# A change to a kernel

A Trainium2 kernel in Tile for eight cores. Each change is traced through the code before it is run; then its result is given, and at the end why.

## The inputs

From the reference program:

~~~python
kernel_name = 'mk_seq_preln_d1_jaxref_r8_8ba3ef'
~~~

The reference program's inputs, by name, type and shape, before any split over the cores:

~~~text
L0_attn_x: bfloat16 [4, 1024, 128]
L0_attn_Wq: bfloat16 [128, 128]
L0_attn_bq: bfloat16 [128]
L0_attn_Wk: bfloat16 [128, 128]
L0_attn_bk: bfloat16 [128]
L0_attn_Wv: bfloat16 [128, 128]
L0_attn_bv: bfloat16 [128]
L0_attn_Wo: bfloat16 [128, 128]
L0_attn_bo: bfloat16 [128]
L0_ffn_Wg: bfloat16 [128, 8]
L0_ffn_Ws1: bfloat16 [128, 256]
L0_ffn_Ws3: bfloat16 [128, 256]
L0_ffn_Ws2: bfloat16 [256, 128]
L0_ffn_We1: bfloat16 [8, 128, 256]
L0_ffn_We3: bfloat16 [8, 128, 256]
L0_ffn_We2: bfloat16 [8, 256, 128]
~~~

## The kernel

This version passes the check below.

~~~python
from contextlib import ExitStack
import ml_dtypes
import numpy as np
from concourse import bass, mybir
BF = mybir.dt.bfloat16
FH = mybir.dt.float16
F32 = mybir.dt.float32
ACT = mybir.ActivationFunctionType
ALU = mybir.AluOpType
ENG = mybir.EngineType
EPS = 1e-5
H, NS = 16, 4
MASKED = -60000.0
SCALE = 1.0 / float(np.sqrt(8.0))
def input_shard_spec():
    return {"L0_attn_x": (("core_a", "core_b"), None, None)}
def kernel(tc, ins, outs):
    nc = tc.nc
    out = outs[0]
    x = ins["L0_attn_x"]
    pid = nc.partition_id()
    par = nc.snap(pid & 1)
    k = np.arange(128)[:, None]
    i = np.arange(64)[None, :]
    masks = np.stack([np.where(k <= 2 * i + p, 0.0, MASKED) for p in range(2)], 0).astype(np.float16)
    mask_d = nc.inline_tensor(masks, name="causal_masks")
    hm = np.zeros((128, H, 128), np.float16)
    for h in range(H):
        hm[8 * h : 8 * h + 8, h, :] = 1.0
    hm_d = nc.inline_tensor(hm, name="head_masks")
    id_d = nc.inline_tensor(np.eye(128, dtype=ml_dtypes.bfloat16), name="ident")
    idh_d = nc.inline_tensor(np.eye(128, dtype=np.float16), name="ident_h")
    sel = np.zeros((8, 8, 128), np.float16)
    for e in range(8):
        sel[e, e, :] = 1.0
    sel_d = nc.inline_tensor(sel, name="expert_sel")
    with ExitStack() as st:
        cp = st.enter_context(tc.sbuf_pool(name="const", bufs=1))
        wk = st.enter_context(tc.sbuf_pool(name="work", bufs=2))
        pp = st.enter_context(tc.sbuf_pool(name="probs", bufs=8))
        sm = st.enter_context(tc.sbuf_pool(name="small", bufs=4))
        ff = st.enter_context(tc.sbuf_pool(name="ffn", bufs=4))
        psS = st.enter_context(tc.psum_pool(name="psS", bufs=2))
        psA = st.enter_context(tc.psum_pool(name="psA", bufs=1))
        psH = st.enter_context(tc.psum_pool(name="psH", bufs=2))
        x_sb = cp.tile([128, 8, 128], BF, name="x_sb")
        xv = x[0].rearrange("(s p) d -> p s d", p=128)
        ident = cp.tile([128, 128], BF, name="ident_sb")
        wraw = cp.tile([128, 4, 128], BF, name="wraw")
        bqk = cp.tile([128, 2], BF, name="bqk")
        hmask = cp.tile([128, H, 128], FH, name="hmask")
        bvo = cp.tile([128, 2, 128], BF, name="bvo")
        cmask = cp.tile([128, 64], FH, name="cmask")
        idh = cp.tile([128, 128], FH, name="idh")
        xq = cp.tile([128, NS, 128], BF, name="xq")
        wg = cp.tile([128, 8], BF, name="wg")
        esel = cp.tile([8, 8, 128], FH, name="esel")
        w1 = cp.tile([128, 9, 256], BF, name="w1")
        w3 = cp.tile([128, 9, 256], BF, name="w3")
        w2 = cp.tile([128, 9, 2, 128], BF, name="w2")
        def attn_in(nm):
            return ins["L0_attn_" + nm]
        def ffn_in(nm):
            return ins["L0_ffn_" + nm]
        nc.sync.dma_start(out=x_sb[:, 0:2, :], in_=xv[:, 0:2, :])
        nc.scalar.dma_start(out=ident[:], in_=id_d[:, :])
        nc.sync.dma_start(out=wraw[:, 0, :], in_=attn_in("Wq")[:, :])
        nc.scalar.dma_start(out=wraw[:, 1, :], in_=attn_in("Wk")[:, :])
        nc.sync.dma_start(out=idh[:], in_=idh_d[:, :])
        nc.sync.dma_start(out=bqk[:, 0:1], in_=attn_in("bq")[:, None])
        nc.sync.dma_start(out=bqk[:, 1:2], in_=attn_in("bk")[:, None])
        nc.sync.dma_start(out=hmask[:, 0:8, :], in_=hm_d[:, 0:8, :])
        nc.sync.dma_start(out=wraw[:, 2, :], in_=attn_in("Wv")[:, :])
        nc.sync.dma_start(out=bvo[:, 0, :], in_=attn_in("bv")[None, :].to_broadcast([128, 128]))
        nc.sync.dma_start(out=hmask[:, 8:16, :], in_=hm_d[:, 8:16, :])
        nc.sync.dma_start(out=x_sb[:, 2:8, :], in_=xv[:, 2:8, :])
        nc.sync.dma_start(out=wraw[:, 3, :], in_=attn_in("Wo")[:, :])
        nc.sync.dma_start(out=bvo[:, 1, :], in_=attn_in("bo")[None, :].to_broadcast([128, 128]))
        nc.gpsimd.dma_start(out=cmask[:], in_=mask_d[bass.ds(par, 1), :, :].rearrange("o k i -> (o k) i"))
        nc.gpsimd.dma_start(
            out=xq[:], in_=x[0].rearrange("(j p t) d -> p j t d", p=128, t=2)[:, :, bass.ds(par, 1), :].rearrange("p j t d -> p j (t d)")
        )
        nc.sync.dma_start(out=wg[:], in_=ffn_in("Wg")[:, :])
        nc.sync.dma_start(out=esel[:], in_=sel_d[:, :, :])
        nc.sync.dma_start(out=w1[:, 8, :], in_=ffn_in("Ws1")[:, :])
        nc.sync.dma_start(out=w3[:, 8, :], in_=ffn_in("Ws3")[:, :])
        nc.sync.dma_start(out=w2[:, 8], in_=ffn_in("Ws2").rearrange("(c f) d -> f c d", f=128))
        nc.sync.dma_start(out=w1[:, 0:8, :], in_=ffn_in("We1").rearrange("e d f -> d e f"))
        nc.sync.dma_start(out=w3[:, 0:8, :], in_=ffn_in("We3").rearrange("e d f -> d e f"))
        for c in range(2):
            nc.sync.dma_start(out=w2[:, 0:8, c, :], in_=ffn_in("We2").rearrange("e (c f) d -> c f e d", f=128)[c])
        nhalf = cp.tile([128, 8], F32, name="nhalf")
        vaug = cp.tile([128, 8, H, 9], BF, name="vaug")
        bqkf = cp.tile([128, 2], F32, name="bqkf")
        idf = cp.tile([128, 128], F32, name="idf")
        wT = cp.tile([128, 3, 128], BF, name="wT")
        woT = cp.tile([128, 128], F32, name="woT")
        epst = cp.tile([128, 1], F32, name="epst")
        xn = cp.tile([128, 8, 128], FH, name="xn")
        xT = cp.tile([128, 8, 128], FH, name="xT")
        kT = cp.tile([128, 8, 128], FH, name="kT")
        qm = [cp.tile([128, H, 128], FH, name=f"qm{j}") for j in range(NS)]
        mv = cp.tile([128, 8, 2], F32, name="mv")
        rstd = cp.tile([128, 8], F32, name="rstd")
        xb = cp.tile([128, NS, 128], F32, name="xb")
        osb = [cp.tile([128, 128], BF, name=f"osb{j}") for j in range(NS)]
        every = [cp.tile([128, 8, 128], BF, name=f"every{j}") for j in range(NS)]
        xTq = xT[:].rearrange("p s t -> p (s t)").rearrange("p (j i t) -> p j i t", j=NS, t=2)
        sched = tc.manual_schedule(engines={ENG.PE, ENG.Activation, ENG.DVE, ENG.Pool})
        st.enter_context(sched)
        def bn(src, mvt):
            stt = sm.tile([128, 6], F32, name="bnst")
            nc.vector.bn_stats(stt[:], src)
            nc.vector.bn_aggr(mvt, stt[:])
        def p_stats(j):
            for s in (2 * j, 2 * j + 1):
                bn(x_sb[:, s, :], mv[:, s, :])
        def p_rstd_pool(j):
            sl = slice(2 * j, 2 * j + 2)
            ve = sm.tile([128, 2], F32, name="ve")
            nc.vector.tensor_scalar_add(ve[:], mv[:, sl, 1], EPS)
            nc.gpsimd.tensor_tensor(rstd[:, sl], ve[:], nhalf[:, 0:2], ALU.pow)
        def p_xn(j, eng):
            for s in (2 * j, 2 * j + 1):
                eng.tensor_scalar(xn[:, s, :], x_sb[:, s, :], mv[:, s, 0:1], rstd[:, s : s + 1], ALU.subtract, ALU.mult)
        def p_xT(j):
            sl = slice(2 * j, 2 * j + 2)
            pt = psH.tile([128, 2, 128], FH, tag="hg", name="pt")
            for s in (2 * j, 2 * j + 1):
                nc.tensor.transpose(pt[:, s - 2 * j, :], xn[:, s, :], idh[:])
            nc.vector.tensor_copy(xT[:, sl, :], pt[:])
        def p_qk(j):
            sl = slice(2 * j, 2 * j + 2)
            pk = psH.tile([128, 512], F32, tag="hg", name="pk")
            nc.tensor.matmul(pk[:, 0:128], wT[:, 0, :], xTq[:, j, :, bass.ds(par, 1)], start=True, stop=True)
            nc.tensor.matmul(pk[:, 256:512], wT[:, 1, :], xT[:, sl, :], start=True, stop=True)
            q = wk.tile([128, 128], FH, name="q")
            nc.vector.tensor_scalar_add(q[:], pk[:, 0:128], bqkf[:, 0:1])
            kp = pk[:, 256:512].rearrange("p (s t) -> p s t", s=2)
            if j == 0:
                nc.scalar.activation(kT[:, sl, :], kp, ACT.Identity, bias=bqkf[:, 1:2])
            else:
                nc.vector.tensor_scalar_add(kT[:, sl, :], kp, bqkf[:, 1:2])
            n = 8 if j < 2 else 4
            eng = nc.vector if j < 2 else nc.gpsimd
            for g in range(0, H, n):
                eng.tensor_tensor(qm[j][:, g : g + n, :], q[:].unsqueeze(1).to_broadcast([128, n, 128]), hmask[:, g : g + n, :], ALU.mult)
        def p_v(j):
            pv_ = psH.tile([128, 2, 128], F32, tag="hg", name="pvp")
            for s in (2 * j, 2 * j + 1):
                nc.tensor.matmul(pv_[:, s - 2 * j, :], xT[:, s, :], wT[:, 2, :], start=True, stop=True)
            for s in (2 * j, 2 * j + 1):
                nc.vector.tensor_tensor(
                    vaug[:, s, :, 0:8],
                    pv_[:, s - 2 * j, :].rearrange("p (h d) -> p h d", h=H),
                    bvo[:, 0, :].rearrange("p (h d) -> p h d", h=H),
                    ALU.add,
                )
        units = []
        for j in range(NS):
            order = [2 * j, 2 * j + 1] + list(range(2 * j))
            for kb in order:
                if kb == 2 * j + 1:
                    units.append((j, kb, list(range(16)), 64))
                else:
                    units.append((j, kb, list(range(8)), 0))
                    units.append((j, kb, list(range(8, 16)), 0))
        n_u = len(units)
        s_tiles, p_tiles, pv_t = {}, {}, {}
        last_of = {j: max(u for u in range(n_u) if units[u][0] == j) for j in range(NS)}
        pv_left = {j: sum(len(un[2]) for un in units if un[0] == j) for j in range(NS)}
        pv_first = {j: True for j in range(NS)}
        def e_qk(u):
            j, kb, heads, c0 = units[u]
            n = len(heads)
            s = psS.tile([128, 1024], F32, tag="S", name="S")
            s_tiles[u] = s
            for g in range(2):
                hs = heads[g * n // 2 : (g + 1) * n // 2]
                m = kb >= 2 * j
                nc.tensor.matmul(
                    s[:, 512 * g : 512 * (g + 1)], kT[:, kb, :], qm[j][:, hs[0] : hs[-1] + 1, c0:128], start=True, stop=not m
                )
                if m:
                    sv = s[:, 512 * g : 512 * (g + 1)].rearrange("p (h q) -> p h q", h=n // 2)[:, :, 0:64]
                    nc.tensor.matmul(sv, idh[:], cmask[:].unsqueeze(1).to_broadcast([128, n // 2, 64]), start=False, stop=True)
        def e_exp(u):
            j, kb, heads, c0 = units[u]
            n, w = len(heads), 128 - c0
            p = pp.tile([128, n, w], BF, tag="P", name="P")
            p_tiles[u] = p
            nc.scalar.activation(p[:], s_tiles.pop(u)[:].rearrange("p (h q) -> p h q", h=n), ACT.Exp, scale=SCALE)
        def e_pv(u):
            j, kb, heads, c0 = units[u]
            if j not in pv_t:
                pv_t[j] = psA.tile([128, H, 9], F32, tag="pv", name="pv")
            p = p_tiles.pop(u)
            for a, h in enumerate(heads):
                pv_left[j] -= 1
                nc.tensor.matmul(
                    pv_t[j][c0:128, h, :], p[:, a, :], vaug[:, kb, h, :], start=pv_first[j], stop=pv_left[j] == 0, skip_group_check=True
                )
                pv_first[j] = False
        x1s, x2Ts, ys = {}, {}, {}
        def g_post(j, tail):
            pv = pv_t[j]
            rl = sm.tile([128, H], F32, name="rl")
            nc.vector.reciprocal(rl[:], pv[:, :, 8])
            a = wk.tile([128, H, 8], F32, name="a")
            nc.vector.tensor_tensor(a[:], pv[:, :, 0:8], rl[:].unsqueeze(2).to_broadcast([128, H, 8]), ALU.mult)
            yield
            pt = psH.tile([128, 128], F32, tag="hg", name="pat")
            nc.tensor.transpose(pt[:], a[:].rearrange("p h d -> p (h d)"), idf[:])
            aT = wk.tile([128, 128], F32, name="aT")
            nc.vector.tensor_copy(aT[:], pt[:])
            yield
            po = psH.tile([128, 128], F32, tag="hg", name="po")
            nc.tensor.matmul(po[:], aT[:], woT[:], start=True, stop=True)
            x1 = wk.tile([128, 128], F32, name="x1")
            x1s[j] = x1
            nc.vector.tensor_tensor(x1[:], po[:], xb[:, j, :], ALU.add)
            mv2 = sm.tile([128, 2], F32, name="mv2")
            bn(x1[:], mv2[:])
            ve = sm.tile([128, 1], F32, name="ve2")
            nc.vector.tensor_scalar_add(ve[:], mv2[:, 1:2], EPS)
            r2 = sm.tile([128, 1], F32, name="r2")
            nc.gpsimd.tensor_tensor(r2[:], ve[:], nhalf[:, 0:1], ALU.pow)
            yield
            xn2 = wk.tile([128, 128], FH, name="xn2")
            nc.vector.tensor_scalar(xn2[:], x1[:], mv2[:, 0:1], r2[:], ALU.subtract, ALU.mult)
            pt2 = psH.tile([128, 128], FH, tag="hg", name="pt2")
            nc.tensor.transpose(pt2[:], xn2[:], idh[:])
            x2T = wk.tile([128, 9, 128], FH, name="x2T")
            x2Ts[j] = x2T
            nc.vector.tensor_copy(x2T[:, 8, :], pt2[:])
            yield
            pg = psH.tile([128, 8], F32, tag="hg", name="pg")
            nc.tensor.matmul(pg[:], x2T[:, 8, :], wg[:], start=True, stop=True)
            th = sm.tile([128, 8], F32, name="th")
            nc.scalar.activation(th[:], pg[:], ACT.Tanh, scale=0.5)
            g = sm.tile([128, 8], F32, name="g")
            nc.vector.tensor_scalar(g[:], th[:], 0.5, 0.5, ALU.mult, ALU.add)
            m8 = sm.tile([128, 8], F32, name="m8")
            nc.vector.max(m8[:], g[:])
            den = sm.tile([128, 1], F32, name="den")
            nc.vector.tensor_tensor(den[:], m8[:, 0:1], m8[:, 1:2], ALU.add)
            nc.vector.memset(m8[:, 2:8], -1.0)
            rest = sm.tile([128, 8], F32, name="rest")
            nc.vector.match_replace(rest[:], m8[:], g[:], 0.0)
            rden = sm.tile([128, 1], F32, name="rden")
            nc.vector.reciprocal(rden[:], den[:])
            seln = sm.tile([128, 8], F32, name="seln")
            nc.vector.tensor_tensor(seln[:], g[:], rest[:], ALU.subtract)
            wgt = sm.tile([128, 8], FH, name="wgt")
            nc.vector.tensor_scalar(wgt[:], seln[:], rden[:], None, ALU.mult)
            yield
            if tail:
                yield from g_ffn_unit(j, 8, tail)
            pwt = psH.tile([8, 128], FH, tag="hg", name="pwt")
            nc.tensor.transpose(pwt[:], wgt[:], idh[:])
            wgT = sm.tile([8, 128], FH, name="wgT")
            nc.vector.tensor_copy(wgT[:], pwt[:])
            yield
            for c in range(2):
                pb = psH.tile([128, 4, 128], F32, tag="hg", name="pb")
                for e in range(4):
                    nc.tensor.matmul(pb[:, e, :], esel[:, 4 * c + e, :], wgT[:], start=True, stop=True)
                nc.vector.tensor_tensor(
                    x2T[:, 4 * c : 4 * c + 4, :], pb[:], x2T[:, 8, :].unsqueeze(1).to_broadcast([128, 4, 128]), ALU.mult
                )
                yield
        pend_w2 = []
        def flush_w2(keep=0):
            while len(pend_w2) > keep:
                pend_w2.pop(0)()
        def g_ffn_unit(j, e, tail):
            x2T = x2Ts[j]
            if e == 8:
                ys[j] = psA.tile([128, 128], F32, tag="y", name="y")
            y = ys[j]
            hg = psH.tile([128, 2, 2, 128], F32, tag="hg", name="hg")
            for f in range(2):
                nc.tensor.matmul(hg[:, 0, f, :], w1[:, e, 128 * f : 128 * f + 128], x2T[:, 8, :], start=True, stop=True)
            for f in range(2):
                nc.tensor.matmul(hg[:, 1, f, :], w3[:, e, 128 * f : 128 * f + 128], x2T[:, e, :], start=True, stop=True)
            b = ff.tile([128, 2, 128], BF, name="fb")
            if tail:
                a = ff.tile([128, 2, 128], BF, name="fa")
                nc.scalar.activation(a[:], hg[:, 0], ACT.Silu)
            else:
                t = ff.tile([128, 2, 128], BF, name="t")
                nc.scalar.activation(t[:], hg[:, 0], ACT.Tanh, scale=0.5)
                a = ff.tile([128, 2, 128], BF, name="fa")
                nc.vector.scalar_tensor_tensor(a[:], t[:], 1.0, hg[:, 0], ALU.add, ALU.mult)
            nc.vector.tensor_tensor(b[:], a[:], hg[:, 1], ALU.mult)
            flush_w2(1)
            def w2_mm():
                for f in range(2):
                    nc.tensor.matmul(y[:], b[:, f, :], w2[:, e, f, :], start=(e == 8 and f == 0), stop=(e == 7 and f == 1))
            pend_w2.append(w2_mm)
            yield
        def g_ffn(j, tail):
            for e in range(8) if tail else (8, 0, 1, 2, 3, 4, 5, 6, 7):
                yield from g_ffn_unit(j, e, tail)
            flush_w2()
            nc.vector.scalar_tensor_tensor(
                osb[j][:], ys[j][:], 1.0 / 3.0 if tail else 1.0 / 6.0, x1s[j][:], ALU.mult, ALU.add
            )
        ov = out.rearrange("b (j p t) d -> j p b t d", j=NS, t=2)
        def send(j):
            inc = cc.remote_dma_broadcast_einops(every[j][:], osb[j][:], remote_sem=cc.sems[j], repeat="R p f -> S p R f")
            cc.wait_inc(cc.sems[j], inc, acquire=[every[j][:]])
            nc.sync.dma_start(out=ov[j], in_=every[j][:].rearrange("p (b t) d -> p b t d", t=2))
        cc = st.enter_context(tc.collective(replica_groups=[list(range(8))], shared_outs=[e[:] for e in every], sems=NS))
        nc.gpsimd.memset(nhalf[:], -0.5)
        nc.gpsimd.memset(vaug[:, :, :, 8:9], 1.0)
        nc.vector.memset(epst[:], EPS)
        warm = cp.tile([128, 512], FH, name="warm")
        nc.vector.memset(warm[:], 0.0)
        wps = psA.tile([128, 512], F32, tag="y", name="wps")
        for _ in range(9):
            nc.tensor.matmul(wps[:], warm[:, 0:128], warm[:], start=True, stop=True)
        nc.gpsimd.tensor_copy(idf[:], ident[:])
        p_stats(0)
        sd = sm.tile([128, 2], F32, name="sd")
        nc.scalar.activation(sd[:], mv[:, 0:2, 1], ACT.Sqrt, bias=epst[:])
        nc.vector.reciprocal(rstd[:, 0:2], sd[:])
        pw = psH.tile([128, 2, 128], BF, tag="hg", name="pw")
        for n in range(2):
            nc.tensor.transpose(pw[:, n, :], wraw[:, n, :], ident[:])
        nc.scalar.copy(wT[:, 0:2, :], pw[:])
        nc.scalar.preload_act_table(ACT.Exp)
        p_xn(0, nc.vector)
        p_xT(0)
        nc.vector.tensor_copy(bqkf[:], bqk[:])
        p_qk(0)
        e_qk(0)
        pw2 = psH.tile([128, 2, 128], BF, tag="hg", name="pw2")
        for n in range(2):
            nc.tensor.transpose(pw2[:, n, :], wraw[:, 2 + n, :], ident[:])
        nc.vector.tensor_copy(wT[:, 2, :], pw2[:, 0, :])
        p_v(0)
        nc.vector.tensor_copy(woT[:], pw2[:, 1, :])
        for j in (1, 2, 3):
            p_stats(j)
            p_rstd_pool(j)
        for j in (1, 2, 3):
            p_xn(j, nc.gpsimd)
        def g_prologue():
            p_xT(1)
            p_qk(1)
            yield
            p_v(1)
            nc.gpsimd.tensor_tensor(xb[:], xq[:], bvo[:, 1, :].unsqueeze(1).to_broadcast([128, NS, 128]), ALU.add)
            yield
            for j in (2, 3):
                p_xT(j)
                yield
                p_qk(j)
                yield
                p_v(j)
                yield
        pros, posts, ffns = [g_prologue()], [], []
        def step(queue):
            while queue:
                if next(queue[0], "end") != "end":
                    return True
                queue.pop(0)
            return False
        def g_slot_post(j):
            yield from g_post(j, False)
            ffns.append(g_slot_ffn(j))
        def g_slot_ffn(j):
            yield from g_ffn(j, False)
            send(j)
        pend_pv = []
        for u in range(n_u):
            e_exp(u)
            if u + 1 < n_u:
                e_qk(u + 1)
            pend_pv.append((u + 1, u))
            step(ffns)
            for dl, v in sorted(pend_pv):
                if dl <= u:
                    e_pv(v)
                    pend_pv.remove((dl, v))
                    if pv_left[units[v][0]] == 0 and units[v][0] < NS - 1:
                        posts.append(g_slot_post(units[v][0]))
                        next(posts[-1])
            step(pros)
            step(posts)
        for dl, v in sorted(pend_pv):
            e_pv(v)
        while step(posts) or step(ffns):
            pass
        nc.scalar.preload_act_table_set("silu_and_others")
        for _ in g_post(NS - 1, True):
            pass
        for _ in g_ffn(NS - 1, True):
            pass
        send(NS - 1)
~~~

## The check

Each version is built for the chip and then run in the instruction-level simulator with its race detector on. The run must end, and the outputs must be finite and agree with the reference within bounds. A version can fail by a data race, a semaphore race, a deadlock, NaN or inf, wrong values, a read of memory that it has not written, or a refusal by the build. The simulator fills memory that was never written with NaN and refuses most reads of bytes that still belong to an earlier tile. Tile gives a tile its slot at its first write; tiles of one tag take their slots in the order in which the code first writes them, while other ready work may be reordered; a deadlock over slots is found when the kernel is built.

## Change 1, to the kernel above

~~~diff
--- before.py
+++ after.py
@@ -108,6 +108,7 @@
         xTq = xT[:].rearrange("p s t -> p (s t)").rearrange("p (j i t) -> p j i t", j=NS, t=2)
         sched = tc.manual_schedule(engines={ENG.PE, ENG.Activation, ENG.DVE, ENG.Pool})
         st.enter_context(sched)
+        qs = {}
         def bn(src, mvt):
             stt = sm.tile([128, 6], F32, name="bnst")
             nc.vector.bn_stats(stt[:], src)
@@ -135,16 +136,15 @@
             nc.tensor.matmul(pk[:, 0:128], wT[:, 0, :], xTq[:, j, :, bass.ds(par, 1)], start=True, stop=True)
             nc.tensor.matmul(pk[:, 256:512], wT[:, 1, :], xT[:, sl, :], start=True, stop=True)
             q = wk.tile([128, 128], FH, name="q")
+            qs[j] = q
             nc.vector.tensor_scalar_add(q[:], pk[:, 0:128], bqkf[:, 0:1])
             kp = pk[:, 256:512].rearrange("p (s t) -> p s t", s=2)
             if j == 0:
                 nc.scalar.activation(kT[:, sl, :], kp, ACT.Identity, bias=bqkf[:, 1:2])
             else:
                 nc.vector.tensor_scalar_add(kT[:, sl, :], kp, bqkf[:, 1:2])
-            n = 8 if j < 2 else 4
-            eng = nc.vector if j < 2 else nc.gpsimd
-            for g in range(0, H, n):
-                eng.tensor_tensor(qm[j][:, g : g + n, :], q[:].unsqueeze(1).to_broadcast([128, n, 128]), hmask[:, g : g + n, :], ALU.mult)
+        def p_qm(j, eng, h0, n):
+            eng.tensor_tensor(qm[j][:, h0 : h0 + n, :], qs[j][:].unsqueeze(1).to_broadcast([128, n, 128]), hmask[:, h0 : h0 + n, :], ALU.mult)
         def p_v(j):
             pv_ = psH.tile([128, 2, 128], F32, tag="hg", name="pvp")
             for s in (2 * j, 2 * j + 1):
@@ -202,7 +202,7 @@
                 )
                 pv_first[j] = False
         x1s, x2Ts, ys = {}, {}, {}
-        def g_post(j, tail):
+        def g_post(j):
             pv = pv_t[j]
             rl = sm.tile([128, H], F32, name="rl")
             nc.vector.reciprocal(rl[:], pv[:, :, 8])
@@ -234,17 +234,21 @@
             x2Ts[j] = x2T
             nc.vector.tensor_copy(x2T[:, 8, :], pt2[:])
             yield
+        def e_gate(j):
+            x2T = x2Ts[j]
             pg = psH.tile([128, 8], F32, tag="hg", name="pg")
             nc.tensor.matmul(pg[:], x2T[:, 8, :], wg[:], start=True, stop=True)
             th = sm.tile([128, 8], F32, name="th")
             nc.scalar.activation(th[:], pg[:], ACT.Tanh, scale=0.5)
+            return th
+        def e_topk(th):
             g = sm.tile([128, 8], F32, name="g")
             nc.vector.tensor_scalar(g[:], th[:], 0.5, 0.5, ALU.mult, ALU.add)
             m8 = sm.tile([128, 8], F32, name="m8")
             nc.vector.max(m8[:], g[:])
             den = sm.tile([128, 1], F32, name="den")
+            nc.vector.memset(m8[:, 2:8], -1.0)
             nc.vector.tensor_tensor(den[:], m8[:, 0:1], m8[:, 1:2], ALU.add)
-            nc.vector.memset(m8[:, 2:8], -1.0)
             rest = sm.tile([128, 8], F32, name="rest")
             nc.vector.match_replace(rest[:], m8[:], g[:], 0.0)
             rden = sm.tile([128, 1], F32, name="rden")
@@ -253,74 +257,131 @@
             nc.vector.tensor_tensor(seln[:], g[:], rest[:], ALU.subtract)
             wgt = sm.tile([128, 8], FH, name="wgt")
             nc.vector.tensor_scalar(wgt[:], seln[:], rden[:], None, ALU.mult)
-            yield
-            if tail:
-                yield from g_ffn_unit(j, 8, tail)
+            return wgt
+        def e_wgt(wgt):
             pwt = psH.tile([8, 128], FH, tag="hg", name="pwt")
             nc.tensor.transpose(pwt[:], wgt[:], idh[:])
             wgT = sm.tile([8, 128], FH, name="wgT")
             nc.vector.tensor_copy(wgT[:], pwt[:])
+            return wgT
+        def e_wx(j, wgT, c):
+            x2T = x2Ts[j]
+            pb = psH.tile([128, 4, 128], F32, tag="hg", name="pb")
+            for e in range(4):
+                nc.tensor.matmul(pb[:, e, :], esel[:, 4 * c + e, :], wgT[:], start=True, stop=True)
+            nc.vector.tensor_tensor(x2T[:, 4 * c : 4 * c + 4, :], pb[:], x2T[:, 8, :].unsqueeze(1).to_broadcast([128, 4, 128]), ALU.mult)
+        def g_route(j):
+            wgt = e_topk(e_gate(j))
+            yield
+            wgT = e_wgt(wgt)
             yield
             for c in range(2):
-                pb = psH.tile([128, 4, 128], F32, tag="hg", name="pb")
-                for e in range(4):
-                    nc.tensor.matmul(pb[:, e, :], esel[:, 4 * c + e, :], wgT[:], start=True, stop=True)
-                nc.vector.tensor_tensor(
-                    x2T[:, 4 * c : 4 * c + 4, :], pb[:], x2T[:, 8, :].unsqueeze(1).to_broadcast([128, 4, 128]), ALU.mult
-                )
+                e_wx(j, wgT, c)
                 yield
         pend_w2 = []
         def flush_w2(keep=0):
             while len(pend_w2) > keep:
                 pend_w2.pop(0)()
-        def g_ffn_unit(j, e, tail):
-            x2T = x2Ts[j]
+        def mm_h(o, j, e):
+            for f in range(2):
+                nc.tensor.matmul(o[:, f, :], w1[:, e, 128 * f : 128 * f + 128], x2Ts[j][:, 8, :], start=True, stop=True)
+        def mm_g(o, j, e):
+            for f in range(2):
+                nc.tensor.matmul(o[:, f, :], w3[:, e, 128 * f : 128 * f + 128], x2Ts[j][:, e, :], start=True, stop=True)
+        def mm_y(j, b, e):
+            for f in range(2):
+                nc.tensor.matmul(ys[j][:], b[:, f, :], w2[:, e, f, :], start=(e == 8 and f == 0), stop=(e == 7 and f == 1))
+        def g_ffn_unit(j, e):
             if e == 8:
                 ys[j] = psA.tile([128, 128], F32, tag="y", name="y")
-            y = ys[j]
             hg = psH.tile([128, 2, 2, 128], F32, tag="hg", name="hg")
-            for f in range(2):
-                nc.tensor.matmul(hg[:, 0, f, :], w1[:, e, 128 * f : 128 * f + 128], x2T[:, 8, :], start=True, stop=True)
-            for f in range(2):
-                nc.tensor.matmul(hg[:, 1, f, :], w3[:, e, 128 * f : 128 * f + 128], x2T[:, e, :], start=True, stop=True)
+            mm_h(hg[:, 0], j, e)
+            mm_g(hg[:, 1], j, e)
+            t = ff.tile([128, 2, 128], BF, name="t")
+            nc.scalar.activation(t[:], hg[:, 0], ACT.Tanh, scale=0.5)
+            a = ff.tile([128, 2, 128], BF, name="fa")
+            nc.vector.scalar_tensor_tensor(a[:], t[:], 1.0, hg[:, 0], ALU.add, ALU.mult)
             b = ff.tile([128, 2, 128], BF, name="fb")
-            if tail:
-                a = ff.tile([128, 2, 128], BF, name="fa")
-                nc.scalar.activation(a[:], hg[:, 0], ACT.Silu)
-            else:
-                t = ff.tile([128, 2, 128], BF, name="t")
-                nc.scalar.activation(t[:], hg[:, 0], ACT.Tanh, scale=0.5)
-                a = ff.tile([128, 2, 128], BF, name="fa")
-                nc.vector.scalar_tensor_tensor(a[:], t[:], 1.0, hg[:, 0], ALU.add, ALU.mult)
             nc.vector.tensor_tensor(b[:], a[:], hg[:, 1], ALU.mult)
             flush_w2(1)
-            def w2_mm():
-                for f in range(2):
-                    nc.tensor.matmul(y[:], b[:, f, :], w2[:, e, f, :], start=(e == 8 and f == 0), stop=(e == 7 and f == 1))
-            pend_w2.append(w2_mm)
-            yield
-        def g_ffn(j, tail):
-            for e in range(8) if tail else (8, 0, 1, 2, 3, 4, 5, 6, 7):
-                yield from g_ffn_unit(j, e, tail)
+            pend_w2.append(lambda: mm_y(j, b, e))
+            yield
+        def e_out(j, k):
+            nc.vector.scalar_tensor_tensor(osb[j][:], ys[j][:], k, x1s[j][:], ALU.mult, ALU.add)
+        def g_ffn(j):
+            for e in (8, 0, 1, 2, 3, 4, 5, 6, 7):
+                yield from g_ffn_unit(j, e)
             flush_w2()
-            nc.vector.scalar_tensor_tensor(
-                osb[j][:], ys[j][:], 1.0 / 3.0 if tail else 1.0 / 6.0, x1s[j][:], ALU.mult, ALU.add
-            )
+            e_out(j, 1.0 / 6.0)
+        def last_slot(j):
+            for _ in g_post(j):
+                pass
+            th = e_gate(j)
+            ys[j] = psA.tile([128, 128], F32, tag="y", name="y")
+            silu, prod = {}, {}
+            def e_silu(es, h):
+                silu[es] = ff.tile([128, len(es), 2, 128], BF, name="tsilu")
+                nc.scalar.activation(silu[es][:], h, ACT.Silu)
+            def e_prod(es, g):
+                prod[es] = ff.tile([128, len(es), 2, 128], BF, name="tprod")
+                nc.vector.tensor_tensor(prod[es][:], silu[es][:], g, ALU.mult)
+            def e_y(es):
+                for n, e in enumerate(es):
+                    mm_y(j, prod[es][:, n], e)
+            hg = psH.tile([128, 2, 1, 2, 128], F32, tag="hg", name="hg8")
+            mm_h(hg[:, 0, 0], j, 8)
+            mm_g(hg[:, 1, 0], j, 8)
+            pairs = ((0, 1), (2, 3), (4, 5), (6, 7))
+            h_t, g_t = {}, {}
+            def e_h(es):
+                if es[0] < 4:
+                    s = psS.tile([128, 2, 2, 2, 128], F32, tag="S", name="S")
+                    h_t[es], g_t[es] = s[:, 0], s[:, 1]
+                else:
+                    h_t[es] = psA.tile([128, 2, 2, 128], F32, tag="pv", name="h45")[:] if es[0] == 4 else psS.tile([128, 2, 2, 2, 128], F32, tag="S", name="S")[:, 0]
+                for n, e in enumerate(es):
+                    mm_h(h_t[es][:, n], j, e)
+                e_silu(es, h_t[es])
+            def e_g(es):
+                if es not in g_t:
+                    g_t[es] = psH.tile([128, 2, 2, 128], F32, tag="hg", name="g2")[:]
+                for n, e in enumerate(es):
+                    mm_g(g_t[es][:, n], j, e)
+                e_prod(es, g_t[es])
+            e_silu((8,), hg[:, 0])
+            for es in pairs[:3]:
+                e_h(es)
+            wgt = e_topk(th)
+            e_prod((8,), hg[:, 1])
+            wgT = e_wgt(wgt)
+            e_wx(j, wgT, 0)
+            e_wx(j, wgT, 1)
+            e_y((8,))
+            for n, es in enumerate(pairs):
+                e_g(es)
+                if n == 0:
+                    e_h(pairs[3])
+                if n > 0:
+                    e_y(pairs[n - 1])
+            e_y(pairs[3])
+            e_out(j, 1.0 / 3.0)
         ov = out.rearrange("b (j p t) d -> j p b t d", j=NS, t=2)
         def send(j):
             inc = cc.remote_dma_broadcast_einops(every[j][:], osb[j][:], remote_sem=cc.sems[j], repeat="R p f -> S p R f")
             cc.wait_inc(cc.sems[j], inc, acquire=[every[j][:]])
             nc.sync.dma_start(out=ov[j], in_=every[j][:].rearrange("p (b t) d -> p b t d", t=2))
         cc = st.enter_context(tc.collective(replica_groups=[list(range(8))], shared_outs=[e[:] for e in every], sems=NS))
+        warm = cp.tile([128, 512], FH, name="warm")
+        nc.vector.memset(warm[:], 0.0)
+        nc.vector.memset(epst[:], EPS)
         nc.gpsimd.memset(nhalf[:], -0.5)
         nc.gpsimd.memset(vaug[:, :, :, 8:9], 1.0)
-        nc.vector.memset(epst[:], EPS)
-        warm = cp.tile([128, 512], FH, name="warm")
-        nc.vector.memset(warm[:], 0.0)
+        nc.gpsimd.tensor_copy(idf[:], ident[:])
         wps = psA.tile([128, 512], F32, tag="y", name="wps")
-        for _ in range(9):
-            nc.tensor.matmul(wps[:], warm[:, 0:128], warm[:], start=True, stop=True)
-        nc.gpsimd.tensor_copy(idf[:], ident[:])
+        def warm_up(n):
+            for _ in range(n):
+                nc.tensor.matmul(wps[:], warm[:, 0:128], warm[:], start=True, stop=True)
+        warm_up(6)
         p_stats(0)
         sd = sm.tile([128, 2], F32, name="sd")
         nc.scalar.activation(sd[:], mv[:, 0:2, 1], ACT.Sqrt, bias=epst[:])
@@ -328,37 +389,59 @@
         pw = psH.tile([128, 2, 128], BF, tag="hg", name="pw")
         for n in range(2):
             nc.tensor.transpose(pw[:, n, :], wraw[:, n, :], ident[:])
+        warm_up(2)
         nc.scalar.copy(wT[:, 0:2, :], pw[:])
         nc.scalar.preload_act_table(ACT.Exp)
         p_xn(0, nc.vector)
+        nc.vector.tensor_copy(bqkf[:], bqk[:])
         p_xT(0)
-        nc.vector.tensor_copy(bqkf[:], bqk[:])
         p_qk(0)
+        p_qm(0, nc.vector, 0, 8)
         e_qk(0)
         pw2 = psH.tile([128, 2, 128], BF, tag="hg", name="pw2")
         for n in range(2):
             nc.tensor.transpose(pw2[:, n, :], wraw[:, 2 + n, :], ident[:])
-        nc.vector.tensor_copy(wT[:, 2, :], pw2[:, 0, :])
+        nc.scalar.copy(wT[:, 2, :], pw2[:, 0, :])
+        p_qm(0, nc.vector, 8, 8)
+        p_stats(1)
+        p_rstd_pool(1)
         p_v(0)
-        nc.vector.tensor_copy(woT[:], pw2[:, 1, :])
-        for j in (1, 2, 3):
-            p_stats(j)
-            p_rstd_pool(j)
-        for j in (1, 2, 3):
-            p_xn(j, nc.gpsimd)
+        p_xn(1, nc.vector)
+        nc.scalar.copy(woT[:], pw2[:, 1, :])
+        p_xT(1)
         def g_prologue():
-            p_xT(1)
             p_qk(1)
+            p_qm(1, nc.vector, 0, 8)
+            yield
+            p_stats(2)
+            p_rstd_pool(2)
+            nc.gpsimd.tensor_tensor(xb[:], xq[:], bvo[:, 1, :].unsqueeze(1).to_broadcast([128, NS, 128]), ALU.add)
+            p_qm(1, nc.vector, 8, 8)
             yield
             p_v(1)
-            nc.gpsimd.tensor_tensor(xb[:], xq[:], bvo[:, 1, :].unsqueeze(1).to_broadcast([128, NS, 128]), ALU.add)
-            yield
-            for j in (2, 3):
-                p_xT(j)
-                yield
-                p_qk(j)
-                yield
-                p_v(j)
+            p_xn(2, nc.vector)
+            yield
+            p_xT(2)
+            p_stats(3)
+            p_rstd_pool(3)
+            yield
+            p_qk(2)
+            p_qm(2, nc.gpsimd, 0, 4)
+            yield
+            p_qm(2, nc.gpsimd, 4, 4)
+            p_xn(3, nc.vector)
+            p_v(2)
+            yield
+            p_qm(2, nc.gpsimd, 8, 4)
+            p_xT(3)
+            yield
+            p_qm(2, nc.gpsimd, 12, 4)
+            p_qk(3)
+            yield
+            p_v(3)
+            yield
+            for g in range(0, H, 4):
+                p_qm(3, nc.gpsimd, g, 4)
                 yield
         pros, posts, ffns = [g_prologue()], [], []
         def step(queue):
@@ -368,17 +451,18 @@
                 queue.pop(0)
             return False
         def g_slot_post(j):
-            yield from g_post(j, False)
+            yield from g_post(j)
+            yield from g_route(j)
             ffns.append(g_slot_ffn(j))
         def g_slot_ffn(j):
-            yield from g_ffn(j, False)
+            yield from g_ffn(j)
             send(j)
         pend_pv = []
         for u in range(n_u):
             e_exp(u)
             if u + 1 < n_u:
                 e_qk(u + 1)
-            pend_pv.append((u + 1, u))
+            pend_pv.append((u + (2 if u < 8 else 1), u))
             step(ffns)
             for dl, v in sorted(pend_pv):
                 if dl <= u:
@@ -386,7 +470,7 @@
                     pend_pv.remove((dl, v))
                     if pv_left[units[v][0]] == 0 and units[v][0] < NS - 1:
                         posts.append(g_slot_post(units[v][0]))
-                        next(posts[-1])
+                        step(posts)
             step(pros)
             step(posts)
         for dl, v in sorted(pend_pv):
@@ -394,8 +478,5 @@
         while step(posts) or step(ffns):
             pass
         nc.scalar.preload_act_table_set("silu_and_others")
-        for _ in g_post(NS - 1, True):
-            pass
-        for _ in g_ffn(NS - 1, True):
-            pass
+        last_slot(NS - 1)
         send(NS - 1)
~~~

### Trace

1. Hunks in order.
 - `qs = {}`; `p_qk` stores `q`; the mask multiplies move to `p_qm(j, eng, h0, n)` (wk tag `q`, `qm[j]`).
 - `g_post` splits into `g_post`, `e_gate`, `e_topk`, `e_wgt`, `e_wx`, `g_route`; the memset of `m8[:, 2:8]` moves above the `den` add.
 - The FFN splits into `mm_h`, `mm_g`, `mm_y`, `e_out`; new `last_slot` uses tags `hg`, `S`, `pv`, `y` and new ff tiles `tsilu`, `tprod`.
 - Set-up order: warm-up becomes 6 + 2 matmuls, `idf` is copied earlier, two copies of `pw2` go to ScalarE, slot 1 work comes forward.
 - `g_prologue` is cut into more steps; PV deadline is `u + 2` for `u < 8`; `next(posts[-1])` becomes `step(posts)`.

2. Set-up. `p_qm(0, nc.vector, 0, 8)` precedes `e_qk(0)`, which reads heads 0-7. `p_qm(0, nc.vector, 8, 8)` precedes `e_qk(1)`. `bqkf` is written before `p_qk(0)`, and `epst` before the Sqrt. `wps` gets two more writes under its own name; the next `y` tile is first written far later, in FFN 0. Nobody reads `wps`.

3. Is tag `hg` (two slots) overheld at `pw2`? Order is `pw2`, `pvp`, then `pt` of `p_xT(1)`. While `pvp` is written only `pw2` is live beside it, since both readers of `pk` are already emitted. `nc.scalar.copy(woT[:], pw2[:, 1, :])` comes before `p_xT(1)`, so the third tile finds a slot. ScalarE may read bf16 from PSUM at element alignment and writes SBUF here; the Trainium skill's PSUM page allows any read dtype. Copy sits in every table set, so the preloaded Exp set does not matter.

4. Do the prologue steps keep ahead of the consumers? Units: j=0 has u=0..2, j=1 u=3..9, j=2 u=10..20, j=3 u=21..35. One step runs at the end of each u.
 - u=0: `p_qk(1)`, heads 0-7. u=1: heads 8-15. `e_qk(3)` is emitted at u=2 and `e_qk(4)` at u=3, both later.
 - u=2: `p_v(1)`, `p_xn(2)`, after `p_rstd_pool(2)` at u=1.
 - u=3: `p_xT(2)`, stats 3. u=4: `p_qk(2)`. u=5: `p_xn(3)`, `p_v(2)`. u=6: `p_xT(3)`. u=7: last `qm[2]` part, then `p_qk(3)`. u=8: `p_v(3)`. u=9..12: `qm[3]`.
 - `e_qk(10)` is at u=9 and `e_qk(21)` at u=20. Every producer is emitted first.

5. Tag `q` has two slots and `q` now lives longer. `q2` is written at u=4, after all of `q0`'s reads. `q3` is written at u=7 and takes the slot of `q1`, last read at u=1. `q2` and `q3` then coexist in two slots, and no fifth `q` exists.

6. Pool and DVE order: Pool runs rstd(1), rstd(2), `xb`, rstd(3), then the `qm[2]` parts. DVE's `p_xn(3)` waits for rstd(3), and Pool's multiplies wait for `q` from DVE, emitted earlier. Every cross wait points backwards in the code, so it makes no cycle.

7. PV deadlines. v=0 runs at u=2, v=1 at u=3, v=2 at u=4 (slot 0 complete). v=3 runs at u=5 and needs the single `pv` slot; its readers `reciprocal` and the `a` multiply are emitted by `step(posts)` at u=4. At u=8 v=6 runs, at u=9 v=7 and v=8, at u=10 v=9 (slot 1 complete). Order within each slot is unchanged, and the first matmul still has `c0 = 0`, so its flag clears all quadrants. At most three P tiles wait, of eight.

8. Does `step(posts)` at u=10 advance the wrong generator and leave `pv` of slot 1 unread? Post 0 has 4 yields in `g_post` and 4 in `g_route`. Its calls: u=4 twice (1, 2), u=5..9 (3..7), u=10 inside the PV loop (8). So the call made for slot 1 does indeed go to post 0. The trailing `step(posts)` of u=10 then ends post 0, pops it, and `while queue` goes on to post 1's first yield. The readers of `pv` 1 are thus emitted at u=10. Slot 2's first PV, v=10, has deadline 11. It is emitted afterwards, so DVE's read precedes PE's write in order. The margin is one trip, but it is fixed. Post 1 takes u=10..17 and ends at u=18; slot 2 completes at u=21 with `posts` empty, so its first step is immediate.

9. FFN queue: FFN 0 starts at u=11, has units through u=19, and ends at u=20, where FFN 1 starts; FFN 1 ends at u=29. `x2T` of slot 2 is written at u=23, when slot 0's is finished. `x1` of slot 2 comes at u=22, after `e_out(0)` at u=20. `lambda: mm_y(j, b, e)` closes over each generator's own frame, and `flush_w2()` empties before the next slot replaces anything. `ys[j]` is per slot.

10. `e_topk`: the memset covers columns 2-7 while `den` reads 0 and 1. Values are unchanged, and `match_replace` still follows the memset.

11. `last_slot` shapes. `hg8` is 2·1·2·128 fp32 = 2048 bytes. An `S` tile is 4096 bytes, and its halves `s[:, 0]`, `s[:, 1]` are one bank each. `h45` and `g2` are 2048 bytes. Total banks: S 4, pv 1, y 1, hg 2 = 8. Each matmul output of 128 columns stays in one bank. `prod[es][:, n]` is [128, 2, 128], which `mm_y` indexes legally. `e_prod` has one PSUM input and one SBUF input.

12. Slots in `last_slot`. `S`: pairs 0 and 1 take both; pair 3's `S` is first written after `e_g(pairs[0])`, whose product is the last reader of pair 0's tile. `pv`: slot 3's readers came first in `g_post`. `hg`: `pg`, `hg8`, `pwt`, `pb`, `pb`, `g2`, `g2`; `e_prod((8,), hg[:, 1])` precedes `e_wgt`, so `hg8` is free by then. `tsilu` has five tiles on four buffers; the fifth comes after `e_prod((8,))`. `tprod`'s fifth comes after `e_y((8,))`. No wait points forwards.

13. Accumulation. `mm_y` runs for 8, then 0,1 … 6,7; start falls on e=8, f=0 and stop on e=7, f=1. Nothing else touches the `y` bank between them. The `mm_h` and `mm_g` groups are single matmuls, so a later `first_mm` in their bank clears only bits, not data, as the Trainium skill's PSUM page states. `mm_g` for e < 8 reads `x2T[:, e]` only after both `e_wx` calls. The factor 1/3 with true Silu matches the former tail. Tanh after the silu preload is as in the earlier tail, and the build places a load wherever a set lacks a function.

14. SBUF growth is about 8 KiB on a total near 110 KiB, far below the limit.

15. Weighing: no fault found. The riskiest access is slot 2's first PV write into the sole `pv` buffer after the queue-front `step(posts)`; the trailing `step(posts)` at u=10 closes it. The forecast is that the check passes.

Verdict before the run: it passes the check (chance of passing: 90 in 100).

### Result

The version passed the check.

## Why change 1 passed

A near version read memory that it had not written, or went out of bounds:

~~~text
concourse.bass_interp.WorkerFailure: Worker process crashed during simulation: 1 (exit code 1), 2 (exit code 1), 3 (exit code 1), 4 (exit code 1), 5 (exit code 1), 6 (exit code 1), 7 (exit code 1), 8 (exit code 1)
Worker 1 raised RuntimeError: Attempt to read data for sbuf tensor xb_196 (id: 36) accessed memory that's uninitialized
(The other workers' errors are in this exception's `raised`, and on stderr.)
~~~

From that version to this one:

~~~diff
--- before.py
+++ after.py
@@ -416,4 +416,5 @@
             p_stats(2)
             p_rstd_pool(2)
+            nc.gpsimd.tensor_tensor(xb[:], xq[:], bvo[:, 1, :].unsqueeze(1).to_broadcast([128, NS, 128]), ALU.add)
             p_qm(1, nc.vector, 8, 8)
             yield
@@ -438,5 +439,4 @@
             p_qk(3)
             yield
-            nc.gpsimd.tensor_tensor(xb[:], xq[:], bvo[:, 1, :].unsqueeze(1).to_broadcast([128, NS, 128]), ALU.add)
             p_v(3)
             yield
~~~

The place that the near version broke is the order of `xb`. Post 0 starts at u=4, where it takes two steps, so its third stage, `nc.vector.tensor_tensor(x1[:], po[:], xb[:, j, :], ALU.add)`, is emitted at u=5. `g_prologue` takes one step per unit, and its second step, at u=1, holds `nc.gpsimd.tensor_tensor(xb[:], xq[:], ...)`. The write therefore precedes the read in the code by four units, and Tile makes DVE wait for Pool.

The near version held that line in front of `p_v(3)`, the ninth step, at u=8. The read at u=5 then had no earlier writer to wait for. Tile could only order the later write behind the read. Its message names `xb_196` as uninitialized; the reader is this add of slot 0, since no other line reads `xb` and the later slots reach the add only after u=8. The two differing hunks move only that line.

The deciding rule is that a dependency follows the order in which the code emits accesses. It comes from Tile's tracking of each tile's access history, and the message agrees. The base kernel also wrote `xb` in its second prologue step.

On a chip. No chip run of this version is shown, and a pass in the simulator leaves that open.

The trace in hindsight. The forecast was right. Steps 4 and 8 hold the two schedules that decide it, and both recount correctly: `p_v(3)` falls at u=8, and post 0 takes two steps at u=4. They were never joined for `xb`. Step 6 only lists it ("Pool runs rstd(1), rstd(2), `xb`, rstd(3)"), and step 15 ranks the `pv` buffer as riskiest, so the risk that the near version hit was left unclosed. Step 14's "a total near 110 KiB" was an estimate not added up; the printed tiles come to roughly 103 KiB unpadded, far from the limit. The pass agrees with steps 7, 8 and 12 that `pv`, `S` and `hg` free their slots without a cycle.

To carry over. When a change re-cuts interleaved generators, number the trip at which each shared tile is written and the trip of its first read in the other generator, side inputs such as a bias sum included.
